# A change to a kernel

A Trainium2 kernel in raw Bass. Each change is traced through the code before it is run; then its result is given, and at the end why.

## The inputs

From the reference program:

~~~python
kernel_name = 'mk_early_fusion_d1_tok_img1024_r4_2feb24'
~~~

The reference program's inputs, by name, type and shape:

~~~text
x: float32 [16, 3, 96, 96]
txt: float32 [16, 77, 256]
L0_tok_W: float32 [256, 768]
L0_tok_b: float32 [256]
L0_tok_cls_token: float32 [1, 1, 256]
L0_tok_pos_embedding: float32 [1, 37, 256]
L0_attn_W_q: float32 [256, 256]
L0_attn_b_q: float32 [256]
L0_attn_W_k: float32 [256, 256]
L0_attn_b_k: float32 [256]
L0_attn_W_v: float32 [256, 256]
L0_attn_b_v: float32 [256]
L0_attn_W_a: float32 [256, 256]
L0_attn_b_a: float32 [256]
L0_ffn_Wr: float32 [256, 8]
L0_ffn_br: float32 [8]
L0_ffn_W1: float32 [8, 256, 512]
L0_ffn_b1: float32 [8, 512]
L0_ffn_W2: float32 [8, 512, 256]
L0_ffn_b2: float32 [8, 256]
~~~

## The kernel

This version passes the check below. Parts that the changes do not touch are left out, as marked.

~~~python
from contextlib import ExitStack
import numpy as np
import concourse.bass as bass
from concourse import mybir
F32 = mybir.dt.float32
U32 = mybir.dt.uint32
BF16 = mybir.dt.bfloat16
F32R = mybir.dt.float32r
ALU = mybir.AluOpType
ACT = mybir.ActivationFunctionType
AX = mybir.AxisListType
P = 128
def fusion_block(nc, x, txt, tok_w, tok_b, cls_token, pos, w_q, b_q, w_k, b_k, w_v, b_v, w_a, b_a,
                 w_r, b_r, w_1, b_1, w_2, b_2, out):
    B, C, IMG, _ = x.shape
    _, TXT, D = txt.shape
    PATCH = 16
    SIDE = IMG // PATCH
    NP = SIDE * SIDE
    NI = NP + 1
    T = NI + TXT
    PD = tok_w.shape[1]
    KT = PD // P
    KD = D // P
    E, _, H = w_1.shape
    KH = H // P
    GB = 4
    NG = B // GB
    GT = GB * T
    ROWS = B * SIDE
    W3 = SIDE // 2
    CAP = -(-B * T // P)
    NBLK = E * CAP + 1
    NT = (2 * B * T - E) // P + E
    WCH = KD * H
    EMPTY = 1 << 20
    NX = 4
    UNROLL = 8
    RG = 2
    NR = B // RG
    LN_EPS, A_EPS, DEN_EPS = 1e-5, 1e-6, 1e-6
    with ExitStack() as ctx:
        def sb(name, shape, dt=F32):
            return ctx.enter_context(nc.sbuf_tensor(name, shape, dt))
        def sem(name):
            return ctx.enter_context(nc.semaphore(name))
        bank = [ctx.enter_context(nc.psum_tensor(f"bank{i}", [P, 512], F32)) for i in range(8)]
# ... lines 48 to 59 left out
        before = sb("before", [T, T], BF16)
# ... lines 61 to 74 left out
        block_u = sb("block_u", [NT, 1], U32)
        expert_row = sb("expert_row", [1, NT + UNROLL], U32)
        ids_u = sb("ids_u", [NT, P], U32)
        ids_f = sb("ids_f", [NT, P])
# ... lines 79 to 84 left out
        b2_all = sb("b2_all", [P, E, D])
        gathered = sb("gathered", [P, NX, D])
        bias_cols = sb("bias_cols", [P, 3, KD])
        zeros = sb("zeros", [P, T])
# ... lines 89 to 97 left out
        def size(tensors):
            return sum(mybir.dt.size(dt) * int(np.prod(shape[1:])) for _, shape, dt in tensors)
        def shared(*lists):
            assert all(size(ts) <= size(lists[-1]) for ts in lists), [size(ts) for ts in lists]
            made = []
            for ts in lists[:-1]:
                with ExitStack() as inner:
                    made.append([inner.enter_context(nc.sbuf_tensor(*t)) for t in ts])
            return *made, [ctx.enter_context(nc.sbuf_tensor(*t)) for t in lists[-1]]
# ... lines 107 to 117 left out
        attention_only = [("tokT", [P, KD, B, NI], F32), ("wT", [P, 4, KD, D], F32), ("xT", [P, 2, KD, GT], F32),
                          ("aT", [P, KD, GT], F32), ("gT", [P, KD, GT], F32), ("kT", [P, 2, KD, GT], F32),
                          ("qT", [P, 2, KD, GT], F32), ("v", [T, 2 * GB, D + 1], F32), ("sT", [T, 2, T], F32),
                          ("y2T", [P, 2, KD, T], F32)]
        assert size(attention_only[:2]) <= size(weights) // E and size(attention_only[:5]) >= size(weights) // E
        assert size(attention_only[:6]) >= size(weights) // E * 2 and size(attention_only[:8]) >= size(weights) // E * 3
        (x_rows, x_cols, patches, tok_w_rows, tok_wT, _, tokT, wT, xT, aT, gT, kT, qT, v, sT, y2T), (back,), w_raw, (w_all,) = shared(
            patches_only + [("between", [P, gap_words], F32)] + attention_only,
            [("back", [T, 2, B, D], F32)], [(f"w_raw{e}", [P, 2, 2, WCH], F32) for e in range(E)], weights)
        x_tok = nc.dram_tensor("x_tok", [B * T + P, D], F32).ap()
        slot_ids = nc.dram_tensor("slot_ids", [NBLK * P, 1], U32).ap()
        y_tok = nc.dram_tensor("y_tok", [2 * B * T + NT * P, D], F32).ap()
# ... lines 130 to 132 left out
        iota_ready = sem("iota_ready")
        consts_ready = sem("consts_ready")
        tokw_in = sem("tokw_in")
        x_in = [sem(f"x_in{c}") for c in range(C)]
# ... lines 137 to 203 left out
        xhi_done = sem("xhi_done")
        xlo_done = sem("xlo_done")
        up_mm = sem("up_mm")
        h_done = sem("h_done")
        th_mm = sem("th_mm")
        hhi_done = sem("hhi_done")
        hlo_done = sem("hlo_done")
        down_mm = sem("down_mm")
        y_done = sem("y_done")
        back_in = [sem(f"back_in{i}") for i in range(NG)]
        mixed = sem("mixed")
        stored = sem("stored")
        TURN, PROJ, SCORE, NUM, TURN2, ROUTER = 2, 6, 10, 11, 13, 14
        SLOTS = B + ROUTER + 2
        EARLY = E
        ORDER = (2, 1, 0)
        late = {B + PROJ + 1: EARLY, B + PROJ + 2: EARLY + 1, B + SCORE + 1: EARLY + 2, B + SCORE + 2: EARLY + 3,
                B + SCORE + 3: EARLY + 4, B + SCORE + 4: EARLY + 5}
        V_BANKS = (4, 2, 3, 4)
        NCH = 2 * E
        def w_part(n, part):
            return w_all[:, n // 2, part, n % 2, :]
        def raw_part(n):
            return w_raw[n // 2][:, 1, n % 2, :]
        NSETUP = 3 + C * 2 * 2 + 4
        block = ctx.enter_context(nc.Block())
        @block.sync
        def _(sp):
            for c in range(C):
                for r in range(SIDE):
                    sp.dma_start(x_rows[r * B:(r + 1) * B, c].rearrange("b y w -> b (y w)"),
                                 x[:, c, r * PATCH:(r + 1) * PATCH, :].rearrange("b y w -> b (y w)")).then_inc(x_in[c], 16)
            sp.dma_start(h[NI:T], txt.rearrange("b t d -> t b d")).then_inc(txt_in, 16)
            sp.wait_ge(zeroed, 2)
            sp.dma_start(x_tok[B * T:B * T + P], zero_rows[:]).then_inc(empty_in, 16)
            sp.dma_start(slot_ids.rearrange("(n p) a -> n (p a)", p=P), empty_ids[:]).then_inc(empty_in, 16)
            sp.dma_start(b1_all[:], b_1.rearrange("(a e) n -> a e n", a=1).to_broadcast([P, E, H])).then_inc(bias_in, 16)
            sp.dma_start(b2_all[:], b_2.rearrange("(a e) n -> a e n", a=1).to_broadcast([P, E, D])).then_inc(bias_in, 16)
            def load_matrix(n):
                m, w = (w_1, w_2)[n % 2], n // 2
                sp.dma_start(raw_part(n).rearrange("p (k n) -> p k n", k=(KD, KH)[n % 2]),
                             m[w].rearrange("(k p) n -> p k n", p=P)).then_inc(raw_in[n], 16)
            sp.wait_ge(tok_mm, 4)
            for n in range(EARLY):
                load_matrix(n)
            for b in range(B):
                sp.wait_ge(norm2_done, b + 1)
                sp.dma_start(x_tok[b * T:(b + 1) * T], y2[:, b % 2]).then_inc(x_tok_put[b % 2], 16)
                if b == PROJ + GB - 1:
                    sp.wait_ge(v_mm, B)
                    load_matrix(EARLY)
                    load_matrix(EARLY + 1)
                if b == B - 2:
                    sp.wait_ge(score_mm, B)
                    load_matrix(EARLY + 2)
                    load_matrix(EARLY + 3)
            sp.wait_ge(num_mm, B)
            load_matrix(EARLY + 4)
            load_matrix(EARLY + 5)
            sp.wait_ge(router_mm, B)
            load_matrix(EARLY + 6)
            load_matrix(EARLY + 7)
            for i in range(2):
                sp.wait_ge(put[i], 16 * (NT // 2))
            sp.wait_ge(down_mm, NT)
            for g in range(NG):
                for k in range(2):
                    sp.dma_start(back[:, k, g * GB:(g + 1) * GB, :],
                                 y_tok[k * B * T + g * GT:k * B * T + (g + 1) * GT].rearrange("(b t) d -> t b d", b=GB)).then_inc(back_in[g], 16)
            for g in range(NG):
                sp.wait_ge(mixed, (g + 1) * GB)
                sp.dma_start(out[g * GB:(g + 1) * GB].rearrange("b t d -> t b d"), h[:, g * GB:(g + 1) * GB, :]).then_inc(stored, 16)
            sp.wait_ge(stored, 16 * NG)
        @block.gpsimd
        def _(pool):
            pool.memset(ident[:], 0.0).then_inc(ident_set, 1)
            pool.memset(causal_f[:], 1.0).then_inc(ident_set, 1)
            pool.wait_ge(ident_set, 2)
            pool.affine_select(out=ident[:], in_=ident[:], compare_op=ALU.not_equal, fill=1.0, base=0,
                               pattern=[[-1, P]], channel_multiplier=1).then_inc(ident_ready, 1)
            pool.affine_select(out=causal_f[:], in_=causal_f[:], compare_op=ALU.is_ge, fill=0.0, base=0,
                               pattern=[[1, T]], channel_multiplier=-1).then_inc(causal_ready, 1)
            pool.iota(iota8[:], pattern=[[1, E]], base=0, channel_multiplier=0,
                      allow_small_or_imprecise_dtypes=True).then_inc(iota_ready, 1)
            pool.memset(neg_half[:], -0.5).then_inc(pool_step, 1)
            pool.memset(zero_rows[:], 0.0).then_inc(zeroed, 1)
            pool.iota(empty_ids[:], pattern=[[0, P]], base=EMPTY, channel_multiplier=0).then_inc(zeroed, 1)
            pool.memset(zeros[:], 0.0).then_inc(consts_ready, 1)
            pool.memset(v[:, :, D:D + 1], 1.0).then_inc(consts_ready, 1)
            pool.memset(sT[:], 0.0).then_inc(consts_ready, 1)
            pool.memset(tokT[:, :, :, 0:1], 0.0).then_inc(consts_ready, 1)
            pool.iota(payload[:], pattern=[[T, B], [B * T, 2]], base=0, channel_multiplier=1).then_inc(consts_ready, 1)
            pool.iota(region0[:], pattern=[[CAP * P, E]], base=0, channel_multiplier=0,
                      allow_small_or_imprecise_dtypes=True).then_inc(consts_ready, 1)
            pool.iota(tile_no[:], pattern=[[1, 1]], base=0, channel_multiplier=1,
                      allow_small_or_imprecise_dtypes=True).then_inc(consts_ready, 1)
            pool.iota(steps_of[:], pattern=[[P, CAP]], base=0, channel_multiplier=0,
                      allow_small_or_imprecise_dtypes=True).then_inc(consts_ready, 1)
            pool.iota(spare[:], pattern=[[P, NT]], base=2 * B * T, channel_multiplier=1,
                      allow_small_or_imprecise_dtypes=True).then_inc(consts_ready, 1)
            pool.memset(ones_b[:], 1.0).then_inc(consts_ready, 1)
            pool.memset(before[:], 1.0).then_inc(pool_step, 1)
            pool.wait_ge(pool_step, 2)
            pool.affine_select(out=before[:], in_=before[:], compare_op=ALU.is_gt, fill=0.0, base=0,
                               pattern=[[1, T]], channel_multiplier=-1).then_inc(consts_ready, 1)
            steps = 2
            def low_part(n):
                pool.wait_ge(hi_done, n + 1)
                pool.tensor_tensor(w_part(n, 1), raw_part(n), w_part(n, 0).bitcast(F32), ALU.subtract).then_inc(lo_done, 1)
            def put_ids(g):
                if g == 0:
                    pool.wait_ge(empty_in, 32)
                pool.wait_ge(dest_done, g + 1)
                for b in range(g * RG, (g + 1) * RG):
                    for k in range(2):
                        pool.indirect_dma_start(out=slot_ids, out_offset=bass.IndirectOffsetOnAxis(ap=dest[:, b, k:k + 1], axis=0),
                                                in_=payload[:, b, k:k + 1], in_offset=None).then_inc(ids_put, 16)
            def rstd(b, mv, r, done):
                nonlocal steps
                pool.tensor_scalar(r[:, b:b + 1], mv[:, b, 1:2], LN_EPS, None, ALU.add).then_inc(pool_step, 1)
                steps += 1
                pool.wait_ge(pool_step, steps)
                pool.tensor_tensor(r[:, b:b + 1], r[:, b:b + 1], neg_half[:], ALU.pow).then_inc(done, 1)
            for s in range(SLOTS):
                if s < B:
                    pool.wait_ge(stats1_done, s + 1)
                    rstd(s, mv1, rstd1, rstd1_done)
# ... lines 331 to 333 left out
                g, i = (s - PROJ) // GB, (s - PROJ) % GB
                if 0 <= g < NG and i == 1:
                    pool.wait_ge(proj_done, 6 * g + 2)
                    pool.tensor_scalar(aT[:], aT[:], A_EPS, None, ALU.add).then_inc(a_done, 1)
                if 0 <= g < NG and i == 3:
                    pool.wait_ge(proj_done, 6 * g + 4)
                    pool.wait_ge(scan_done, g + 1)
                    pool.tensor_tensor(kT[:, g % 2], kT[:, g % 2], gT[:], ALU.mult).then_inc(wk_done, 1)
                if s >= ROUTER + RG and (s - ROUTER) % RG == 0 and (s - ROUTER) // RG <= NR:
                    put_ids((s - ROUTER) // RG - 1)
                if 4 <= s < 4 + EARLY:
# ... lines 345 to 347 left out
            pool.indirect_dma_start(out=ids_u[:], out_offset=None, in_=slot_ids.rearrange("(n p) a -> n (p a)", p=P),
                                    in_offset=bass.IndirectOffsetOnAxis(ap=block_u[:], axis=0)).then_inc(ids_in, 16)
            def gather(i):
                if i >= 2:
                    pool.wait_ge(got[i % 2], 16 * (i // 2))
                if i >= NX:
                    pool.wait_ge(tx_mm, i - NX + 1)
                pool.indirect_dma_start(out=gathered[:, i % NX, :], out_offset=None, in_=x_tok,
                                        in_offset=bass.IndirectOffsetOnAxis(ap=get_idx[:, i:i + 1], axis=0)).then_inc(got[i % 2], 16)
            pool.wait_ge(idx_done, 1)
            for i in range(2):
                pool.wait_ge(x_tok_put[i], 8 * B)
            pool.wait_ge(empty_in, 32)
            for i in range(NX + 2):
                gather(i)
            for i in range(NT):
                pool.wait_ge(y_done, i + 1)
                pool.indirect_dma_start(out=y_tok, out_offset=bass.IndirectOffsetOnAxis(ap=put_idx[:, i:i + 1], axis=0),
                                        in_=y_rows[:, i % 2], in_offset=None).then_inc(put[i % 2], 16)
                if i + NX + 2 < NT:
                    gather(i + NX + 2)
        def setup_tiles():
            tiles = []
            for n in range(3):
                tiles.append((512, tok_wT[:, 2 * n:2 * n + 2, :], None))
            for c in range(C):
                for half in range(2):
                    for w in range(2):
                        k = 2 * c + half
                        tiles.append((W3 * ROWS, patches[:, k, :, :, w * W3:(w + 1) * W3].rearrange("p b r w -> p w r b"), W3))
            for i in range(4):
                tiles.append((512, wT[:, i], None))
            return tiles
        def tile_view(n, width, parts):
            v_ = bank[n % 6][:, 0:width]
            if parts:
                return v_.rearrange("p (w r b) -> p w r b", w=parts, b=B)
            return v_.rearrange("p (k n) -> p k n", k=2)
        @block.scalar
        def _(act):
            act.dma_start(tok_w_rows[:], tok_w.rearrange("(m p) d -> p m d", p=P)).then_inc(tokw_in, 16)
            act.dma_start(w_rows[:, 0], w_q.rearrange("(m p) d -> p m d", p=P)).then_inc(w_in, 16)
            act.dma_start(w_rows[:, 1], w_k.rearrange("(m p) d -> p m d", p=P)).then_inc(w_in, 16)
            act.dma_start(w_rows[:, 2], w_a.rearrange("(m p) d -> p m d", p=P)).then_inc(w_in, 16)
            act.dma_start(w_rows[:, 3], w_v.rearrange("(m p) d -> p m d", p=P)).then_inc(w_in, 16)
            act.dma_start(pos_rows[:], pos[0]).then_inc(rows_in, 16)
            act.dma_start(add_rows[1:NI, :], tok_b.rearrange("(a d) -> a d", a=1).to_broadcast([NP, D])).then_inc(rows_in, 16)
            act.dma_start(add_rows[0:1, :], cls_token[0]).then_inc(rows_in, 16)
            with nc.allow_non_contiguous_dma(reason="biases"):
                for i, bias in enumerate((b_q, b_k, b_a)):
                    act.dma_start(bias_cols[:, i, :], bias.rearrange("(m p) -> p m", p=P)).then_inc(small_in, 16)
            act.dma_start(bv_all[:], b_v.rearrange("(a d) -> a d", a=1).to_broadcast([T, D])).then_inc(small_in, 16)
            act.dma_start(br_all[:], b_r.rearrange("(a d) -> a d", a=1).to_broadcast([T, E])).then_inc(small_in, 16)
            act.dma_start(wr[:], w_r.rearrange("(k p) e -> p k e", p=P)).then_inc(small_in, 16)
            for n, (width, dst, parts) in enumerate(setup_tiles()):
                if n % 2 == 0:
                    act.wait_ge(turned, n + 1)
                    nc.scalar.activation(dst, tile_view(n, width, parts), ACT.Copy).then_inc(moved_act, 1)
                if n == 2 + 12:
                    act.wait_ge(consts_ready, 11)
                    for j in range(4):
                        half, m = j // 2, j % 2
                        act.wait_ge(tok_mm, j + 1)
                        nc.scalar.activation(tokT[:, m, half * 8:half * 8 + 8, 1:NI],
                                             bank[6 + j % 2][:, 0:8 * NP].rearrange("p (b n) -> p b n", b=8),
                                             ACT.Copy).then_inc(tok_moved, 1)
            act.wait_ge(small_in, 16 * 6)
            def high_part(n):
                act.wait_ge(raw_in[n], 16)
                nc.scalar.activation(w_part(n, 0), raw_part(n), ACT.Copy).then_inc(hi_done, 1)
            def project(g, w):
                for m in range(KD):
                    j = 2 * ORDER.index(w) + m
                    act.wait_ge(proj_mm, 6 * g + j + 1)
                    dst = (qT[:, g % 2, m], kT[:, g % 2, m], aT[:, m])[w]
                    nc.scalar.activation(dst, bank[2 + m][:, 0:GT], ACT.Sigmoid if w == 2 else ACT.Relu,
                                         bias=bias_cols[:, w, m:m + 1]).then_inc(proj_done, 1)
            for s in range(SLOTS):
                if 0 <= s - TURN < B:
                    b = s - TURN
                    g, i = b // GB, b % GB
                    act.wait_ge(yT_mm, b + 1)
                    if g >= 2:
                        act.wait_ge(v_mm, GB * (g - 1))
                    nc.scalar.activation(xT[:, g % 2, :, i * T:(i + 1) * T],
                                         bank[1][:, 0:KD * T].rearrange("p (k t) -> p k t", k=KD),
                                         ACT.Copy).then_inc(xT_done, 1)
                g, i = (s - PROJ) // GB, (s - PROJ) % GB
                if 0 <= g < NG and i < 3:
                    if i == 0 and g >= 1:
                        act.wait_ge(scan_done, g)
                    if i == 1 and g >= 2:
                        act.wait_ge(score_mm, GB * (g - 1))
                    project(g, ORDER[i])
# ... lines 442 to 457 left out
            nc.scalar.activation(gate2[:, 1], gap[:], ACT.Sigmoid, scale=-1.0).then_inc(gate_sig, 1)
            def high_x(i, par, first=False):
                act.wait_ge(tx_mm, i + 1)
                if not first:
                    act.wait_ge(up_mm, i - 1)
                nc.scalar.activation(xT_hi[:, par], bank[par][:, 0:D].rearrange("p (k t) -> p k t", k=KD), ACT.Copy).then_inc(xhi_done, 1)
            def high_h(i, par, first=False):
                act.wait_ge(th_mm, i + 1)
                if not first:
                    act.wait_ge(down_mm, i - 1)
                nc.scalar.activation(hT_hi[:, par], bank[4 + par][:, :].rearrange("p (k t) -> p k t", k=KH), ACT.Relu).then_inc(hhi_done, 1)
            high_x(0, 0, True)
            high_x(1, 1, True)
            high_h(0, 0, True)
            high_x(2, 0)
            high_h(1, 1, True)
            high_x(3, 1)
            with act.Fori(2, NT - 2, 2) as i:
                for u in range(2):
                    high_h(i + u, u)
# ... lines 478 to 480 left out
        @block.vector
        def _(dve):
            steps = [0]
            def step(ins):
                ins.then_inc(dve_step, 1)
                steps[0] += 1
                dve.wait_ge(dve_step, steps[0])
            def low_part(n):
                dve.wait_ge(hi_done, n + 1)
                nc.vector.tensor_tensor(w_part(n, 1), raw_part(n), w_part(n, 0).bitcast(F32), ALU.subtract).then_inc(lo_done, 1)
            dve.wait_ge(rows_in, 48)
            step(nc.vector.tensor_tensor(pos_rows[:], pos_rows[:], add_rows[:], ALU.add))
            dve.wait_ge(causal_ready, 1)
            nc.vector.tensor_copy(causal[:], causal_f[:]).then_inc(dve_step, 1)
            steps[0] += 1
            for c in range(C):
                dve.wait_ge(x_in[c], 16 * SIDE)
                nc.vector.tensor_copy(x_cols[:, c].rearrange("p w y x -> p y w x"),
                                      x_rows[:, c].rearrange("p y (w x) -> p y w x", x=PATCH)).then_inc(x_sorted, 1)
            for n, (width, dst, parts) in enumerate(setup_tiles()):
                if n % 2 == 1:
                    dve.wait_ge(turned, n + 1)
                    nc.vector.tensor_copy(dst, tile_view(n, width, parts)).then_inc(moved_dve, 1)
            dve.wait_ge(small_in, 16 * 6)
            dve.wait_ge(iota_ready, 1)
            dve.wait_ge(consts_ready, 11)
            dve.wait_ge(dve_step, steps[0])
            dve.wait_ge(txt_in, 16)
            def choose(g):
                dve.wait_ge(router_mm, (g + 1) * RG)
                nc.vector.tensor_tensor(logit[:], bank[0][0:T, 256:256 + RG * E].rearrange("t (b e) -> t b e", b=RG),
                                        br_all[:].rearrange("t (a e) -> t a e", a=1).to_broadcast([T, RG, E]), ALU.add).then_inc(logit_done, 1)
                dve.wait_ge(logit_done, g + 1)
                for i in range(RG):
                    ins = nc.vector.max(top8[:, g * RG + i], logit[:, i])
                step(ins)
                for i in range(RG):
                    ins = nc.vector.max_index(idx8[:, i], top8[:, g * RG + i], logit[:, i])
                step(ins)
                step(nc.vector.tensor_copy(idx_f[:], idx8[:, :, 0:2]))
                for k in range(2):
                    ins = nc.vector.tensor_tensor(picked[:, g % 2, k], iota8[:].rearrange("t (a e) -> t a e", a=1).to_broadcast([T, RG, E]),
                                                  idx_f[:, :, k:k + 1].to_broadcast([T, RG, E]), ALU.is_equal)
                step(ins)
                step(nc.vector.tensor_tensor(picked_b[:, g * RG:(g + 1) * RG], picked[:, g % 2, 0], picked[:, g % 2, 1], ALU.add))
                for b in range(g * RG, (g + 1) * RG):
                    ins = nc.vector.tensor_tensor(tally[:, b + 1], tally[:, b], picked_b[:, b], ALU.add)
                    if b < (g + 1) * RG - 1:
                        step(ins)
                ins.then_inc(picked_done, 1)
            def place(g):
                dve.wait_ge(rank_mm, g + 1)
                nc.vector.tensor_tensor(slot_of[:], bank[6][0:T, 320:320 + RG * E].rearrange("t (b e) -> t b e", b=RG),
                                        region0[:].rearrange("t (a e) -> t a e", a=1).to_broadcast([T, RG, E]), ALU.add).then_inc(slot_read, 1)
                dve.wait_ge(slot_read, g + 1)
                for k in range(2):
                    ins = nc.vector.tensor_tensor(picked[:, g % 2, k], picked[:, g % 2, k], slot_of[:], ALU.mult)
                step(ins)
                step(nc.vector.tensor_reduce(dest_f[:].rearrange("t b k -> t k b"), picked[:, g % 2], AX.X, ALU.add))
                nc.vector.tensor_copy(dest[:, g * RG:(g + 1) * RG], dest_f[:]).then_inc(dest_done, 1)
            step(nc.vector.memset(tally[:, 0], 0.0))
            dve.wait_ge(tok_moved, 2)
            for s in range(SLOTS):
# ... lines 544 to 587 left out
                g, i = (s - PROJ) // GB, (s - PROJ) % GB
                if 0 <= g < NG and i == 2:
                    dve.wait_ge(a_done, g + 1)
                    if g >= 1:
# ... lines 592 to 598 left out
                    ins.then_inc(scan_done, 1)
                if 0 <= g < NG and i == 3:
                    for b in range(g * GB, (g + 1) * GB):
                        dve.wait_ge(v_mm, b + 1)
                        if g >= 2:
                            dve.wait_ge(num_mm, b - 7)
                        nc.vector.tensor_tensor(v[:, b % (2 * GB), 0:D], bank[V_BANKS[b % GB]][0:T, 0:D], bv_all[:], ALU.add).then_inc(v_done, 1)
                if s >= ROUTER and (s - ROUTER) % RG == RG - 1 and (s - ROUTER) // RG < NR:
                    choose((s - ROUTER) // RG)
                if s >= ROUTER + RG and (s - ROUTER) % RG == 0 and (s - ROUTER) // RG <= NR:
                    place((s - ROUTER) // RG - 1)
                if s - 1 in late:
# ... lines 611 to 623 left out
            dve.wait_ge(expert_mm, 1)
            nc.vector.tensor_scalar(expert_row[:, 1:NT + 1], bank[4][0:1, 0:NT], float(E - 1), None, ALU.min).then_inc(expert_done, 1)
            dve.wait_ge(ids_in, 16)
            nc.vector.tensor_copy(ids_f[:], ids_u[:]).then_inc(ids_f_done, 1)
# ... lines 628 to 633 left out
            for n in (NCH - 2, NCH - 1):
                low_part(n)
            dve.wait_ge(bias_in, 32)
            dve.wait_ge(empty_in, 32)
            for i in range(2):
                dve.wait_ge(x_tok_put[i], 8 * B)
            dve.wait_ge(expert_done, 1)
            def low_x(i, par):
                dve.wait_ge(xhi_done, i + 1)
                nc.vector.tensor_tensor(xT_lo[:, par], bank[par][:, 0:D].rearrange("p (k t) -> p k t", k=KD),
                                        xT_hi[:, par].bitcast(F32), ALU.subtract).then_inc(xlo_done, 1)
            def hidden(i, par, e, first=False):
                dve.wait_ge(up_mm, i + 1)
                if not first:
                    dve.wait_ge(th_mm, i - 1)
                nc.vector.tensor_tensor(h_rows[:, par], bank[2 + par][:, :], b1_all[:, e, :], ALU.add).then_inc(h_done, 1)
            def low_h(i, par):
                dve.wait_ge(hhi_done, i + 1)
                nc.vector.scalar_tensor_tensor(out=hT_lo[:, par], in0=bank[4 + par][:, :].rearrange("p (k t) -> p k t", k=KH), scalar=0.0,
                                               in1=hT_hi[:, par].bitcast(F32), op0=ALU.max, op1=ALU.subtract).then_inc(hlo_done, 1)
            def result(i, par, e, first=False, halves=None):
                dve.wait_ge(down_mm, i + 1)
                if not first:
                    dve.wait_ge(put[par], halves)
                nc.vector.tensor_tensor(y_rows[:, par], bank[6 + par][:, 0:D], b2_all[:, e, :], ALU.add).then_inc(y_done, 1)
            def expert(i):
                return dve.value_load(expert_row[0:1, bass.ds(i + 1, 1)], min_val=0, max_val=E - 1)
            low_x(0, 0)
            hidden(0, 0, expert(0), True)
            low_x(1, 1)
            low_h(0, 0)
            hidden(1, 1, expert(1), True)
            low_x(2, 0)
            low_h(1, 1)
            hidden(2, 0, expert(2))
            low_x(3, 1)
            result(0, 0, expert(0), True)
            low_h(2, 0)
            hidden(3, 1, expert(3))
            low_x(4, 0)
            result(1, 1, expert(1), True)
            with dve.Fori(3, NT - 3, 2) as i:
                for u in range(2):
                    par = (1 + u) % 2
                    low_h(i + u, par)
                    hidden(i + u + 1, 1 - par, expert(i + u + 1))
                    low_x(i + u + 2, par)
                    result(i + u - 1, 1 - par, expert(i + u - 1), halves=(i - 1) * 8)
            for i in range(NT - 3, NT):
                low_h(i, i % 2)
                if i + 1 < NT:
                    hidden(i + 1, (i + 1) % 2, expert(i + 1))
                if i + 2 < NT:
                    low_x(i + 2, i % 2)
                result(i - 1, (i - 1) % 2, expert(i - 1), halves=16 * ((i - 1) // 2))
            result(NT - 1, (NT - 1) % 2, expert(NT - 1), halves=16 * ((NT - 1) // 2))
            dve.wait_ge(gate_sig, 2)
            for g in range(NG):
                dve.wait_ge(back_in[g], 32)
                for k in range(2):
                    for b in range(g * GB, (g + 1) * GB):
                        ins = nc.vector.scalar_tensor_tensor(out=h[:, b, :], in0=back[:, k, b], scalar=gate2[:, k, b:b + 1],
                                                             in1=h[:, b, :], op0=ALU.mult, op1=ALU.add)
                        if k == 1:
                            ins.then_inc(mixed, 1)
                    if k == 0:
                        step(ins)
        @block.tensor
        def _(pe):
            pe.wait_ge(ident_ready, 1)
            def tile_free(n):
                if n >= 6:
                    m = n - 6
                    pe.wait_ge(moved_act if m % 2 == 0 else moved_dve, m // 2 + 1)
            pe.wait_ge(tokw_in, 16)
            n = 0
            for t in range(3):
                tile_free(n)
                for k in range(2):
                    for m in range(KD):
                        ins = nc.tensor.transpose(bank[n % 6][:, (2 * k + m) * P:(2 * k + m + 1) * P],
# ... lines 715 to 754 left out
            for s in range(SLOTS):
# ... lines 756 to 781 left out
                if 0 <= s - NUM < B:
# ... lines 783 to 787 left out
                    if ranked:
                        pe.wait_ge(slot_read, ranked)
                    nc.tensor.matmul(bank[6][0:T, 0:D + 1], sT[:, b % 2], v[:, b % (2 * GB), :], start=True, stop=True).then_inc(num_mm, 1)
                g, i = (s - PROJ) // GB, (s - PROJ) % GB
                if 0 <= g < NG and i < 3:
                    if i == 0:
                        pe.wait_ge(xT_done, GB * (g + 1))
                    for m in range(KD):
                        j = 6 * g + 2 * i + m
                        if j >= 2:
                            pe.wait_ge(proj_done, j - 1)
                        if i == 0 and g:
                            pe.wait_ge(v_done, GB * (g - 1) + 2 + m)
                        for k in range(KD):
                            ins = nc.tensor.matmul(bank[2 + m][:, 0:GT], wT[:, ORDER[i], k, m * P:(m + 1) * P], xT[:, g % 2, k, :],
                                                   start=(k == 0), stop=(k == KD - 1))
                        ins.then_inc(proj_mm, 1)
                if 0 <= g < NG and i == 3:
                    for c in range(GB):
                        if c in (1, 2):
# ... lines 808 to 822 left out
                if 0 <= s - ROUTER < B:
# ... lines 824 to 831 left out
                                               start=(k == 0), stop=(k == KD - 1))
                    ins.then_inc(router_mm, 1)
                if s >= ROUTER + RG and (s - ROUTER) % RG == 0 and (s - ROUTER) // RG <= NR:
                    g = (s - ROUTER) // RG - 1
                    pe.wait_ge(picked_done, g + 1)
                    pe.wait_ge(fin_done, min(B, s - NUM + 1))
                    for n, (ones, of) in enumerate(((before, picked_b), (ones_b, tally))):
                        ins = nc.tensor.matmul(bank[6][0:T, 320:320 + RG * E], ones[:],
                                               of[:, g * RG:(g + 1) * RG, :].rearrange("t b e -> t (b e)"), start=(n == 0), stop=(n == 1))
                    ins.then_inc(rank_mm, 1)
                    ranked = g + 1
            nc.tensor.matmul(bank[5][0:NT, 0:E], ones_b[:, 0:NT], tally[:, B, :], start=True, stop=True).then_inc(count_mm, 1)
            pe.wait_ge(block_done, 1)
            nc.tensor.transpose(bank[4][0:1, 0:NT], of_tile[:, 0:1], ident[0:NT, 0:NT]).then_inc(expert_mm, 1)
            pe.wait_ge(ids_f_done, 1)
            pe.wait_ge(slot_read, NR)
            nc.tensor.transpose(bank[6][:, 0:NT], ids_f[:], ident[0:NT, 0:NT]).then_inc(ids_mm, 1)
            def turn_x(i, par, buf, got_value, first=False):
                pe.wait_ge(got[par], got_value)
                if not first:
                    pe.wait_ge(xlo_done, i - 1)
                for k in range(KD):
                    ins = nc.tensor.transpose(bank[par][:, k * P:(k + 1) * P], gathered[:, buf, k * P:(k + 1) * P], ident[:])
                ins.then_inc(tx_mm, 1)
            PASSES = ((0, 0), (0, 1), (1, 0))
            def expert(i):
                return pe.value_load(expert_row[0:1, bass.ds(i + 1, 1)], min_val=0, max_val=E - 1)
            def up(i, par, e, first=False):
                pe.wait_ge(lo_done, 2 * e + 2)
                pe.wait_ge(xlo_done, i + 1)
                if not first:
                    pe.wait_ge(h_done, i - 1)
                for n, (a, c) in enumerate(PASSES):
                    for k in range(KD):
                        ins = nc.tensor.matmul(bank[2 + par][:, :], (xT_hi, xT_lo)[a][:, par, k, :], w_all[:, e, c, 0, k * H:(k + 1) * H],
                                               start=(n + k == 0), stop=(n == 2 and k == KD - 1))
                ins.then_inc(up_mm, 1)
            def turn_h(i, par, first=False):
                pe.wait_ge(h_done, i + 1)
                if not first:
                    pe.wait_ge(hlo_done, i - 1)
                for k in range(KH):
                    ins = nc.tensor.transpose(bank[4 + par][:, k * P:(k + 1) * P], h_rows[:, par, k * P:(k + 1) * P], ident[:])
                ins.then_inc(th_mm, 1)
            def down(i, par, e, first=False):
                pe.wait_ge(hlo_done, i + 1)
                if not first:
                    pe.wait_ge(y_done, i - 1)
                for n, (a, c) in enumerate(PASSES):
                    for k in range(KH):
                        ins = nc.tensor.matmul(bank[6 + par][:, 0:D], (hT_hi, hT_lo)[a][:, par, k, :], w_all[:, e, c, 1, k * D:(k + 1) * D],
                                               start=(n + k == 0), stop=(n == 2 and k == KH - 1))
                ins.then_inc(down_mm, 1)
            pe.wait_ge(expert_done, 1)
            pe.wait_ge(idx_done, 1)
            turn_x(0, 0, 0, 16, True)
            turn_x(1, 1, 1, 16, True)
            up(0, 0, expert(0), True)
            turn_h(0, 0, True)
            up(1, 1, expert(1), True)
            turn_x(2, 0, 2, 32)
            def tile_step(i, n, e_down, e_up):
                turn_h(i, n % 2)
                up(i + 1, (n + 1) % 2, e_up)
                turn_x(i + 2, n % 2, (n + 2) % NX, (i - n % 2) * 8 + 32)
                down(i - 1, (n + 1) % 2, e_down)
            turn_h(1, 1, True)
            up(2, 0, expert(2))
            turn_x(3, 1, 3, 32)
            down(0, 0, expert(0), True)
            turn_h(2, 0)
            up(3, 1, expert(3))
            turn_x(4, 0, 0, 48)
            down(1, 1, expert(1), True)
            tile_step(3, 3, expert(2), expert(4))
            assert NX < NT - 2 * NX and (NT - 2 * NX - NX) % UNROLL == 0 and UNROLL % NX == 0
            with pe.Fori(NX, NT - 2 * NX, UNROLL) as i:
                _, e_of = nc.values_load_multi_w_load_instructions(expert_row[0:1, bass.ds(i, UNROLL + 2)], engines=[mybir.EngineType.PE],
                                                                   min_val=0, max_val=E - 1)
                for n in range(UNROLL):
                    tile_step(i + n, n, e_of[n], e_of[n + 2])
            for i in range(NT - 2 * NX, NT - 2):
                tile_step(i, i % NX, expert(i - 1), expert(i + 1))
            turn_h(NT - 2, 0)
            up(NT - 1, 1, expert(NT - 1))
            down(NT - 3, 1, expert(NT - 3))
            turn_h(NT - 1, 1)
            down(NT - 2, 0, expert(NT - 2))
            down(NT - 1, 1, expert(NT - 1))
_INS = ['x', 'txt', 'L0_tok_W', 'L0_tok_b', 'L0_tok_cls_token', 'L0_tok_pos_embedding', 'L0_attn_W_q', 'L0_attn_b_q',
        'L0_attn_W_k', 'L0_attn_b_k', 'L0_attn_W_v', 'L0_attn_b_v', 'L0_attn_W_a', 'L0_attn_b_a', 'L0_ffn_Wr', 'L0_ffn_br',
        'L0_ffn_W1', 'L0_ffn_b1', 'L0_ffn_W2', 'L0_ffn_b2']
_OUTS = [((16, 114, 256), 'float32')]
def kernel(**inputs):
    import numpy as _np
    import concourse.bacc as _bacc
    from concourse import mybir as _mybir
    from concourse.bass_utils import run_bass_kernel_spmd as _run
    nc = _bacc.Bacc("TRN2", target_bir_lowering=False, num_devices=1)
    arrays, args = {}, []
    for name in _INS:
        a = _np.ascontiguousarray(inputs[name])
        arrays[f"in_{name}_dram"] = a
        args.append(nc.dram_tensor(f"in_{name}_dram", a.shape, _mybir.dt.from_np(a.dtype), kind="ExternalInput").ap())
    for i, (shape, dtype) in enumerate(_OUTS):
        dt = _mybir.dt.from_np(_np.dtype(dtype))
        args.append(nc.dram_tensor(f"out_{i}_dram", shape, dt, kind="ExternalOutput").ap())
    fusion_block(nc, *args)
    r = _run(nc, [arrays], core_ids=[0])
    return r.results[0]["out_0_dram"]
~~~

## The check

Each version is built for the chip and then run in the instruction-level simulator with its race detector on. The run must end, and the outputs must be finite and agree with the reference within bounds. A version can fail by a data race, a semaphore race, a deadlock, NaN or inf, wrong values, a read of memory that it has not written, or a refusal by the build. The simulator fills memory that was never written with NaN and refuses most reads of bytes that still belong to an earlier tile. The race detector takes semaphore waits and drains, with what follows from them, as order. Queue order serves between TensorE's matmuls and transposes, except in the row-tile case below; on another engine it does not order a compute instruction's write after an earlier compute instruction's read, whatever the distance. It also counts as data races, when nothing orders them, two engines on one PSUM bank and 32-partition quadrant, reads included; two matmuls from different row tiles of one tiling mode into one bank and quadrant; and two Pool instructions in which different Q7 cores both read or both write the same 16 partitions, the cores being counted from each operand's start partition. A wait on an engine's compute instruction covers its earlier compute instructions. Most reads of SBUF or PSUM bytes last written under another tensor's name are refused, padding included.

## Change 1, to the kernel above

~~~diff
--- before.py
+++ after.py
@@ -226,6 +226,10 @@
         def raw_part(n):
             return w_raw[n // 2][:, 1, n % 2, :]
         NSETUP = 3 + C * 2 * 2 + 4
+        assert NX < NT - 2 * NX and (NT - 3 * NX) % UNROLL == 0 and UNROLL % NX == 0
+        def experts_from(i, engine):
+            return nc.values_load_multi_w_load_instructions(expert_row[0:1, bass.ds(i, UNROLL + 2)], engines=[engine],
+                                                            min_val=0, max_val=E - 1)[1]
         block = ctx.enter_context(nc.Block())
         @block.sync
         def _(sp):
@@ -656,37 +660,40 @@
                 if not first:
                     dve.wait_ge(put[par], halves)
                 nc.vector.tensor_tensor(y_rows[:, par], bank[6 + par][:, 0:D], b2_all[:, e, :], ALU.add).then_inc(y_done, 1)
-            def expert(i):
-                return dve.value_load(expert_row[0:1, bass.ds(i + 1, 1)], min_val=0, max_val=E - 1)
+            def tile_step(i, n, e_down, e_up):
+                low_h(i, n % 2)
+                hidden(i + 1, (n + 1) % 2, e_up)
+                low_x(i + 2, n % 2)
+                result(i - 1, (n + 1) % 2, e_down, halves=(i - 1 - (n + 1) % 2) * 8)
+            e_of = experts_from(0, mybir.EngineType.DVE)
             low_x(0, 0)
-            hidden(0, 0, expert(0), True)
+            hidden(0, 0, e_of[1], True)
             low_x(1, 1)
             low_h(0, 0)
-            hidden(1, 1, expert(1), True)
+            hidden(1, 1, e_of[2], True)
             low_x(2, 0)
             low_h(1, 1)
-            hidden(2, 0, expert(2))
+            hidden(2, 0, e_of[3])
             low_x(3, 1)
-            result(0, 0, expert(0), True)
+            result(0, 0, e_of[1], True)
             low_h(2, 0)
-            hidden(3, 1, expert(3))
+            hidden(3, 1, e_of[4])
             low_x(4, 0)
-            result(1, 1, expert(1), True)
-            with dve.Fori(3, NT - 3, 2) as i:
-                for u in range(2):
-                    par = (1 + u) % 2
-                    low_h(i + u, par)
-                    hidden(i + u + 1, 1 - par, expert(i + u + 1))
-                    low_x(i + u + 2, par)
-                    result(i + u - 1, 1 - par, expert(i + u - 1), halves=(i - 1) * 8)
-            for i in range(NT - 3, NT):
-                low_h(i, i % 2)
-                if i + 1 < NT:
-                    hidden(i + 1, (i + 1) % 2, expert(i + 1))
-                if i + 2 < NT:
-                    low_x(i + 2, i % 2)
-                result(i - 1, (i - 1) % 2, expert(i - 1), halves=16 * ((i - 1) // 2))
-            result(NT - 1, (NT - 1) % 2, expert(NT - 1), halves=16 * ((NT - 1) // 2))
+            result(1, 1, e_of[2], True)
+            tile_step(3, 3, e_of[3], e_of[5])
+            with dve.Fori(NX, NT - 2 * NX, UNROLL) as i:
+                e_of = experts_from(i, mybir.EngineType.DVE)
+                for n in range(UNROLL):
+                    tile_step(i + n, n, e_of[n], e_of[n + 2])
+            e_of = experts_from(NT - 2 * NX, mybir.EngineType.DVE)
+            for n in range(2 * NX - 2):
+                tile_step(NT - 2 * NX + n, n, e_of[n], e_of[n + 2])
+            low_h(NT - 2, 0)
+            hidden(NT - 1, 1, e_of[2 * NX])
+            result(NT - 3, 1, e_of[2 * NX - 2], halves=(NT - 4) * 8)
+            low_h(NT - 1, 1)
+            result(NT - 2, 0, e_of[2 * NX - 1], halves=(NT - 2) * 8)
+            result(NT - 1, 1, e_of[2 * NX], halves=(NT - 2) * 8)
             dve.wait_ge(gate_sig, 2)
             for g in range(NG):
                 dve.wait_ge(back_in[g], 32)
@@ -854,8 +861,6 @@
                     ins = nc.tensor.transpose(bank[par][:, k * P:(k + 1) * P], gathered[:, buf, k * P:(k + 1) * P], ident[:])
                 ins.then_inc(tx_mm, 1)
             PASSES = ((0, 0), (0, 1), (1, 0))
-            def expert(i):
-                return pe.value_load(expert_row[0:1, bass.ds(i + 1, 1)], min_val=0, max_val=E - 1)
             def up(i, par, e, first=False):
                 pe.wait_ge(lo_done, 2 * e + 2)
                 pe.wait_ge(xlo_done, i + 1)
@@ -884,40 +889,40 @@
                 ins.then_inc(down_mm, 1)
             pe.wait_ge(expert_done, 1)
             pe.wait_ge(idx_done, 1)
-            turn_x(0, 0, 0, 16, True)
-            turn_x(1, 1, 1, 16, True)
-            up(0, 0, expert(0), True)
-            turn_h(0, 0, True)
-            up(1, 1, expert(1), True)
-            turn_x(2, 0, 2, 32)
             def tile_step(i, n, e_down, e_up):
                 turn_h(i, n % 2)
                 up(i + 1, (n + 1) % 2, e_up)
                 turn_x(i + 2, n % 2, (n + 2) % NX, (i - n % 2) * 8 + 32)
                 down(i - 1, (n + 1) % 2, e_down)
+            e_of = experts_from(0, mybir.EngineType.PE)
+            turn_x(0, 0, 0, 16, True)
+            turn_x(1, 1, 1, 16, True)
+            up(0, 0, e_of[1], True)
+            turn_h(0, 0, True)
+            up(1, 1, e_of[2], True)
+            turn_x(2, 0, 2, 32)
             turn_h(1, 1, True)
-            up(2, 0, expert(2))
+            up(2, 0, e_of[3])
             turn_x(3, 1, 3, 32)
-            down(0, 0, expert(0), True)
+            down(0, 0, e_of[1], True)
             turn_h(2, 0)
-            up(3, 1, expert(3))
+            up(3, 1, e_of[4])
             turn_x(4, 0, 0, 48)
-            down(1, 1, expert(1), True)
-            tile_step(3, 3, expert(2), expert(4))
-            assert NX < NT - 2 * NX and (NT - 2 * NX - NX) % UNROLL == 0 and UNROLL % NX == 0
+            down(1, 1, e_of[2], True)
+            tile_step(3, 3, e_of[3], e_of[5])
             with pe.Fori(NX, NT - 2 * NX, UNROLL) as i:
-                _, e_of = nc.values_load_multi_w_load_instructions(expert_row[0:1, bass.ds(i, UNROLL + 2)], engines=[mybir.EngineType.PE],
-                                                                   min_val=0, max_val=E - 1)
+                e_of = experts_from(i, mybir.EngineType.PE)
                 for n in range(UNROLL):
                     tile_step(i + n, n, e_of[n], e_of[n + 2])
-            for i in range(NT - 2 * NX, NT - 2):
-                tile_step(i, i % NX, expert(i - 1), expert(i + 1))
+            e_of = experts_from(NT - 2 * NX, mybir.EngineType.PE)
+            for n in range(2 * NX - 2):
+                tile_step(NT - 2 * NX + n, n, e_of[n], e_of[n + 2])
             turn_h(NT - 2, 0)
-            up(NT - 1, 1, expert(NT - 1))
-            down(NT - 3, 1, expert(NT - 3))
+            up(NT - 1, 1, e_of[2 * NX])
+            down(NT - 3, 1, e_of[2 * NX - 2])
             turn_h(NT - 1, 1)
-            down(NT - 2, 0, expert(NT - 2))
-            down(NT - 1, 1, expert(NT - 1))
+            down(NT - 2, 0, e_of[2 * NX - 1])
+            down(NT - 1, 1, e_of[2 * NX])
 _INS = ['x', 'txt', 'L0_tok_W', 'L0_tok_b', 'L0_tok_cls_token', 'L0_tok_pos_embedding', 'L0_attn_W_q', 'L0_attn_b_q',
         'L0_attn_W_k', 'L0_attn_b_k', 'L0_attn_W_v', 'L0_attn_b_v', 'L0_attn_W_a', 'L0_attn_b_a', 'L0_ffn_Wr', 'L0_ffn_br',
         'L0_ffn_W1', 'L0_ffn_b1', 'L0_ffn_W2', 'L0_ffn_b2']
~~~

### Trace

1. The hunks, in order.
- Hunk 1: moves the assert up, as `(NT - 3 * NX) % UNROLL == 0`, and adds `experts_from(i, engine)`, which loads `UNROLL + 2` = 10 values from `expert_row[0:1, bass.ds(i, UNROLL + 2)]` into registers.
- Hunk 2 (VectorE): removes `expert`, adds `tile_step`, loads `e_of` at 0, in the loop and at `NT - 2 * NX`. The loop becomes `Fori(NX, NT - 2 * NX, UNROLL)` with a new tail. It touches `expert_row`, `b1_all`, `b2_all`, banks 0 to 7, and the waits on `put`, `xhi_done`, `hhi_done`, `up_mm`, `th_mm`, `down_mm`.
- Hunk 3 (TensorE): removes `expert`.
- Hunk 4 (TensorE): the prologue and tail take `e_of` from `experts_from(0, ...)` and `experts_from(NT - 2 * NX, ...)`. The order of calls is kept.

2. Numbers. The output is (16, 114, 256), so B = 16, T = 114, D = 256. `NT = (2 * B * T - E) // P + E` = (3648 − E)//128 + E. The old assert needs (NT − 12) % 8 = 0. E = 8 gives 28 + 8 = 36, and 24 % 8 = 0. The loads end at `EARLY + 7` = 15 = NCH − 1, which agrees with E = 8. So NT = 36. The moved assert reads 4 < 28, 24 % 8 = 0, 8 % 4 = 0, and holds. `expert_row` has `NT + UNROLL` = 44 columns.

3. Who writes `expert_row`? The printed writer is `tensor_scalar(expert_row[:, 1:NT + 1], bank[4][0:1, 0:NT], ...)`, which fills columns 1 to 36 and increments `expert_done`. Column j holds the expert of tile j − 1. Column 0 and columns 37 to 43 are outside that slice. The printed Pool memsets cover `ident`, `causal_f`, `neg_half`, `zero_rows`, `zeros`, `v`, `sT`, `tokT`, `ones_b` and `before`. The VectorE memset covers `tally[:, 0]`. None names `expert_row`. VectorE lines 611 to 623 and 628 to 633 are left out, as are some Pool lines; their content is not guessed at.

4. Columns read before the change. `expert(i)` read column i + 1 for i in 0 to 35, so columns 1 to 36. The TensorE loop ran i = 4, 12, 20 and read columns 4–13, 12–21, 20–29. No read reached column 0 or went past 36, so the passing version needed no writer for those columns.

5. Columns read after the change.
- `experts_from(0, ...)` reads `bass.ds(0, 10)`, columns 0 to 9.
- The loops read 4–13, 12–21 and 20–29 on both engines, all written.
- `experts_from(NT - 2 * NX, ...)` reads `bass.ds(28, 10)`, columns 28 to 37.

Is any of these reads out of bounds? 37 < 44, so no. Are all the bytes written first? Column 0 (bytes 0–3) and column 37 (bytes 148–151) lie outside `1:NT + 1`. Only `e_of[1]` to `e_of[5]` of the first load and `e_of[0]` to `e_of[8]` of the last are used, but the access pattern names all ten elements. On the printed lines, both engines read four bytes that no instruction wrote, at column 0 and again at column 37.

6. What do those bytes hold? `expert_row` is allocated through `sb` at line 76, before the `shared` call, so no other printed tensor is laid over it. It is never-written memory, which holds the NaN fill; taken as U32 that pattern is far above `max_val=E - 1` = 7. The check counts a read of unwritten memory as a failure. The Trainium skill does not say whether `min_val` and `max_val` are enforced at run time. The unused registers `e_of[0]` and `e_of[9]` feed no address and no arithmetic, so no NaN reaches data from them.

7. Ordering of the loads. VectorE runs `dve.wait_ge(expert_done, 1)` just before `experts_from(0, DVE)`, and TensorE runs `pe.wait_ge(expert_done, 1)` before its own. The written columns are therefore ordered against both readers, and nothing writes `expert_row` afterwards in the printed code.

8. Index mapping. With a load at base i, `e_of[j]` is the expert of tile i + j − 1.
- Prologue: `e_of[1]` is tile 0 and `e_of[4]` is tile 3. `tile_step(3, 3, e_of[3], e_of[5])` gives tile 2 to `result(2)` or `down(2)`, and tile 4 to `hidden(4)` or `up(4)`.
- Loop: step i + n uses `e_of[n]` for tile i + n − 1 and `e_of[n + 2]` for tile i + n + 1.
- Tail, base 28: n = 0 to 5 covers steps 28 to 33. `e_of[8]` is tile 35, `e_of[6]` tile 33, `e_of[7]` tile 34, which match NT − 1, NT − 3 and NT − 2.

Every expert goes to its own tile.

9. VectorE coverage and parity. Steps run 3, then 4–27, then 28–33. `low_h` covers 0–33 plus 34 and 35. `hidden` covers 0–34 plus 35. `low_x` covers 0–35, the last from step 33. `result` covers 0–32 plus 33, 34 and 35. Bases 4, 12, 20 and 28 are even, so `n % 2` is the tile's parity, and step 3 passes n = 3. The old order was low_h(i), hidden(i+1), low_x(i+2), result(i−1), with tail low_h(34), hidden(35), result(33), low_h(35), result(34), result(35). The new sequence is instruction for instruction the same, so the bank pairings with ScalarE and TensorE and the `xlo_done`, `h_done`, `hlo_done`, `y_done` counts do not move.

10. The `put` waits. `result(j)` overwrites `y_rows[:, j % 2]` and needs the scatter of tile j − 2 finished, which is `put[j % 2]` ≥ 16·(j // 2). The new formula is (j − j % 2)·8 with j = i − 1.
- Step 3: j = 2, (2 − 0)·8 = 16.
- Step 4: j = 3, (3 − 1)·8 = 16.
- Step 13: j = 12, 96 = 16·6.
- Step 33: j = 32, 256 = 16·16.
- Tail: j = 33 waits 32·8 = 256; j = 34 and j = 35 wait 34·8 = 272 = 16·17.

Is 272 reachable without a cycle? `put[1]` reaches 272 after the scatters of the odd tiles 1 to 33, the last of which waits for `y_done` ≥ 34. A second scatter on the same semaphore issues only after `result(j)` itself, so each value has one way to be met.

11. TensorE tail. The old call passed `i % NX` for i = 28 to 33, that is 0, 1, 2, 3, 0, 1; the new one passes n = 0 to 5. Only `n % 2` and `(n + 2) % NX` are used, and they agree: n = 4 gives buffer 2, n = 5 gives buffer 3. The `got` value for i = 33 is 32·8 + 32 = 288 = 16·18, all the odd gathers. `pe.wait_ge(lo_done, 2 * e + 2)` takes the same experts as before.

12. Build legality. The multi-value load was already used on TensorE; on VectorE it is new. Each engine now has three ten-value loads, and VectorE's loop body grows to eight steps with register-based waits and `b1_all[:, e, :]` offsets. The Trainium skill does not say how many registers an engine has, so a refusal for lack of registers can be neither shown nor excluded. No SBUF or PSUM space is added.

13. Weighing. Waits, parities, banks and expert indices match the passing version, so a race, a deadlock or wrong values are not expected. The one fault on the printed lines is the widened load: column 0 of `expert_row` is read by both engines on every schedule, straight after `expert_done`, and column 37 later, with no printed writer for either. A build refusal over registers would come earlier but rests on nothing printed. A pass would need a writer in the omitted lines or tolerance of the unused values. The forecast is a failure by a read of never-written memory at `experts_from(0, ...)`.

Verdict before the run: it reads memory that it has not written, or goes out of bounds (chance of passing: 36 in 100).

### Result

The version read memory that it had not written, or went out of bounds.

~~~text
RuntimeError: Attempt to read data for sbuf tensor expert_row (id: 34) accessed memory that's partially uninitialized
~~~

## Trying a fix

Step 5 found it. The message's tensor, `expert_row`, is the one whose columns 0 and 37 the ten-value loads take in; "partially uninitialized" fits nine written columns beside one unwritten. The repair below writes the columns outside `1:NT + 1` before `expert_done` rises, which serves both engines' loads.

~~~diff
--- before.py
+++ after.py
@@ -627,4 +627,6 @@
             nc.vector.tensor_tensor(gap[:], top8[:, :, 0], top8[:, :, 1], ALU.subtract).then_inc(gap_done, 1)
             dve.wait_ge(expert_mm, 1)
+            nc.vector.memset(expert_row[:, 0:1], 0)
+            nc.vector.memset(expert_row[:, NT + 1:NT + UNROLL], 0)
             nc.vector.tensor_scalar(expert_row[:, 1:NT + 1], bank[4][0:1, 0:NT], float(E - 1), None, ALU.min).then_inc(expert_done, 1)
             dve.wait_ge(ids_in, 16)
~~~

The two memsets fill columns 0 and 37 to 43, disjoint from the 36 that `tensor_scalar` writes. They precede it on VectorE, so each wait on `expert_done` covers them too. Zero lies within the bounds 0 to 7, and no semaphore count or space total changes. The run got past the build, so a refusal over registers is unlikely. What remains is a fault later in VectorE's new loop, hidden so far; the counts in the trace speak against it. Chance of passing: 90 in 100.

The patched version passed the check.

The run confirms that the written columns end the refusal and that the longer VectorE loop passes; the patched version was not run on a chip. It cures the fault: the memsets give every loaded column a value before `expert_done`, and the change stays whole. They add no wait. Columns 38 to 43 are filled beyond need, as the last load ends at column 37. The memsets change no value that the kernel uses; they end the read of unwritten bytes. The loads are another place to mend, not tried here: the code uses only columns 1 to 5 of the load at base 0 and columns 28 to 36 of the load at base 28, all within the written slice.

## Why change 1 failed

The deciding rule comes from the check: a register load of bytes that were not written fails, and the load's pattern counts whole, even where a value goes unused. The message does not tell which engine or which column came first; the load at base 0 is likely. Before the change, single loads at column i + 1 and TensorE's loop at bases 4, 12 and 20 stayed within the written slice.

On a chip (not run), `e_of[0]` of the first load and `e_of[9]` of the last feed nothing; what a stale value above `max_val` would do there is unsettled.

The trace in hindsight. The forecast was right. Steps 3 and 5 decided it, and both hold. Step 3 left open the VectorE and Pool lines that are not printed; the message shows that they leave part of a loaded range unwritten. Step 2 inferred E = 8 from the assert and the weight loads. The result settles step 12's doubt: the build accepted the register loads on both engines. It settles step 13's doubt too: unused values are not tolerated. Step 6's question about enforcing `max_val` stays open. The second read, at column 37, remains in the patched version, where the memset of `expert_row[:, NT + 1:NT + UNROLL]` covers it.

To carry over. When single-element register loads are replaced by a fixed-width multi-value load, work out the column range for every base, the first and last above all, and compare it with the slice the writer fills. An allocation wider than the written slice keeps the read in bounds but not initialised.
